# A change to a kernel

A Trainium2 kernel in Tile. Each change is traced through the code before it is run; then its result is given, and at the end why.

## The inputs

From the reference program:

~~~python
kernel_name = 'mk_conv_preact_d4_conv_nchw256_9f6c7f'
~~~

The reference program's inputs, by name, type and shape:

~~~text
x: float32 [4, 256, 64, 64]
L0_conv_conv_w: float32 [256, 256]
L0_conv_bn1_g: float32 [256]
L0_conv_bn1_b: float32 [256]
L0_conv_bn1_m: float32 [256]
L0_conv_bn1_v: float32 [256]
L0_conv_dw_w: float32 [256, 1, 3, 3]
L0_conv_dw_b: float32 [256]
L0_conv_dwbn_g: float32 [256]
L0_conv_dwbn_b: float32 [256]
L0_conv_dwbn_m: float32 [256]
L0_conv_dwbn_v: float32 [256]
L0_conv_off_w: float32 [72, 256]
L0_conv_off_b: float32 [72]
L0_conv_mask_w: float32 [36, 256]
L0_conv_mask_b: float32 [36]
L0_conv_inproj_w: float32 [256, 256]
L0_conv_inproj_b: float32 [256]
L0_conv_outproj_w: float32 [256, 256]
L0_conv_outproj_b: float32 [256]
L0_conv_bn2_g: float32 [256]
L0_conv_bn2_b: float32 [256]
L0_conv_bn2_m: float32 [256]
L0_conv_bn2_v: float32 [256]
L0_conv_se_down_w: float32 [64, 256]
L0_conv_se_down_b: float32 [64]
L0_conv_se_up_w: float32 [256, 64]
L0_conv_se_up_b: float32 [256]
L0_conv_fc1_w: float32 [1024, 256]
L0_conv_fc1_b: float32 [1024]
L0_conv_fc2_w: float32 [256, 1024]
L0_conv_fc2_b: float32 [256]
L1_conv_qkv_w: float32 [768, 256, 1, 1]
L1_conv_qkv_bn_scale: float32 [768]
L1_conv_qkv_bn_bias: float32 [768]
L1_conv_agg_dw_w: float32 [768, 1, 5, 5]
L1_conv_agg_dw_b: float32 [768]
L1_conv_agg_pw_w: float32 [768, 1, 1, 1]
L1_conv_agg_pw_b: float32 [768]
L1_conv_proj_w: float32 [256, 512, 1, 1]
L1_conv_proj_bn_scale: float32 [256]
L1_conv_proj_bn_bias: float32 [256]
L2_conv_weights: float32 [589824, 1]
L3_conv_theta_w: float32 [128, 256]
L3_conv_theta_b: float32 [128]
L3_conv_phi_w: float32 [128, 256]
L3_conv_phi_b: float32 [128]
L3_conv_g_w: float32 [128, 256]
L3_conv_g_b: float32 [128]
L3_conv_wz_w: float32 [256, 128]
L3_conv_wz_b: float32 [256]
~~~

## The kernel

This version passes the check below. Parts that the changes do not touch are left out, as marked.

~~~python
from contextlib import ExitStack
from functools import partial
from itertools import cycle
import concourse.bass as bass
import concourse.tile as tile
from concourse import mybir
from concourse.masks import make_identity
F32 = mybir.dt.float32
I32 = mybir.dt.int32
AF = mybir.ActivationFunctionType
ALU = mybir.AluOpType
AX = mybir.AxisListType
PSUM = bass.MemoryType.PSUM
DRAM = bass.MemoryType.DRAM
P = 128
N, C, H, W = 4, 256, 64, 64
HW = H * W
KT = C // P
NB = HW // 512
NT = HW // P
G, PT = 4, 9
Q = G * PT
CT = 8
NCH = NT // CT
RP, WR, UR, BR = 14, 4, 2, 16
RS, BP = RP * PT, RP * BR
BLOCKS = [(p0, min(BP, HW - p0)) for p0 in range(0, HW, BP)]
OB = 16
TY, TX = H + 2, W + 3
LEADS = 12, 14, 16, 18
SLOPE = 0.01
CONVOLVE, OFFSETS, BINARY = NB * 9 + 26, 60, 62
FEED = NB * 40 + 8
LINEAR, LAST = 930, 620
STEPS = 900
CONV, SECOND = NB * 22.5 + 11, 555
EPS_BN = 1e-5
EPS_GN = 1e-5
EPS_ATT = 1e-5
VEC = {}
# ... lines 41 to 50 left out
NVEC = _at
ROWS = {"inproj_b": (0, C), "offmask_b": (C, 3 * Q), "g_b": (C + 3 * Q, P)}
NROWS = C + 3 * Q + P
CON = {"bd": (0, P), "oh": (P, 16), "bx": (P + 16, Q), "by": (P + 16 + Q, CT * Q),
       "gi": (P + 16 + Q + CT * Q, Q), "sel": (P + 16 + 2 * Q + CT * Q, 4 * P),
       "own": (P + 16 + 2 * Q + CT * Q + 4 * P, OB)}
NCON = P + 16 + 2 * Q + CT * Q + 4 * P + OB
class Net:
    def __init__(self, ctx, tc, a, out):
        self.tc, self.nc, self.a, self.out, self.kept = tc, tc.nc, a, out, []
        e = ctx.enter_context
        self.cp = e(tc.tile_pool(name="const", bufs=1, side="left"))
        self.ps1 = e(tc.tile_pool(name="ps1", bufs=1, space=PSUM))
        self.mm = e(tc.tile_pool(name="mm", bufs=3, space=PSUM))
        self.banks, self.alone = cycle(["mm"]), False
        self.dp = e(tc.tile_pool(name="scratch", bufs=1, space=DRAM))
    def ps(self, name="ps"):
        tag = next(self.banks)
        return (self.mm if tag == "mm" else self.ps1).tile([P, 512], F32, name=name, tag=tag)
    def long(self):
        return self.ps1.tile([P, 512], F32, name="ps", tag=next(self.idle)) if self.alone else self.ps()
    def rsqrt(self, pool, v, eps, cols, name):
        nc = self.nc
        ve = pool.tile([P, cols], F32, name=name + "_ve")
        nc.vector.tensor_scalar(ve, v, eps, None, ALU.add)
        r = pool.tile([P, cols], F32, name=name + "_r")
        nc.scalar.activation(r, ve, AF.Sqrt)
        nc.vector.reciprocal(r, r)
        t = pool.tile([P, cols], F32, name=name + "_t")
# ... lines 80 to 84 left out
    def stats(self, st, x, b):
        for k in range(KT):
            self.nc.vector.bn_stats(st[:, k, b, :], x[:, k])
    def groupnorm(self, pool, st, name):
        nc = self.nc
        mv = pool.tile([P, KT, 2], F32, name=name + "_mv")
# ... lines 91 to 93 left out
        pg = self.ps(name + "_pg")
        nc.tensor.matmul(pg[:, 0:KT], self.bd8, mv[:, :, 0], start=True, stop=True)
        mg = pool.tile([P, KT], F32, name=name + "_mg")
        nc.vector.tensor_copy(mg, pg[:, 0:KT])
        d = pool.tile([P, KT], F32, name=name + "_d")
# ... lines 99 to 105 left out
        bi = pool.tile([P, KT], F32, name=name + "_bi")
# ... lines 107 to 109 left out
    def folded(self, pool, out, w, sc, bi, name):
        nc = self.nc
        n = w.shape[2] // P
        ps = self.ps(name + "_pb")
        for m in range(n):
            for k in range(KT):
                nc.tensor.matmul(ps[:, m:m + 1], w[:, k, m * P:(m + 1) * P], bi[:, k:k + 1], start=k == 0, stop=k == KT - 1)
        add = pool.tile([P, n], F32, name=name + "_add")
        nc.vector.tensor_copy(add, ps[:, 0:n])
        for k in range(KT):
            nc.scalar.activation(out[:, k], w[:, k], AF.Identity, scale=sc[:, k:k + 1])
        return add
    def block(self, pool, src, b, name, **more):
        t = pool.tile([P, KT, 512], F32, name=name, **more)
        self.nc.sync.dma_start(t, src[:, :, b * 512:(b + 1) * 512])
        return t
    def vec(self, name, i=0, n=1):
        at = VEC[name][0] + i
        return self.v[:, at:at + n]
    def con(self, name):
        at, n = CON[name]
        return self.cn[:, at:at + n]
    def row(self, name):
        at, n = ROWS[name]
        return self.rows[:, at:at + n]
    def depthwise(self, acc, src, w, k, rows, cols, r0, bias=None, step=lambda cost: cost, out=None):
        nc = self.nc
        for t in range(k * k):
# ... lines 138 to 148 left out
    def products(self, pool, acc, src, w, k, rows, cols, r0, bias, step):
        nc = self.nc
        for t in range(k * k):
            s = src[:, r0 + t // k:r0 + t // k + rows, t % k:t % k + cols]
            if t:
                m = pool.tile([P, rows, cols], F32, name="m", tag="product", bufs=3)
                nc.scalar.activation(m, s, AF.Copy, scale=w[:, t:t + 1])
                nc.gpsimd.tensor_tensor(acc, acc, m, ALU.add)
            else:
                nc.scalar.activation(acc, s, AF.Identity, bias=bias, scale=w[:, t:t + 1])
            yield step(0.5)
    def setup(self):
        nc, cp, a = self.nc, self.cp, self.a
        self.v = cp.tile([P, NVEC], F32, name="vec")
        nc.sync.dma_start(self.v, a["vec"])
        self.cn = cp.tile([P, NCON], F32, name="con")
        nc.sync.dma_start(self.cn, a["con"])
        self.rows = cp.tile([P, NROWS], F32, name="rows")
        nc.sync.dma_start(self.rows, a["rows"])
        self.ow = cp.tile([P, G, C], F32, name="ow")
        nc.sync.dma_start(self.ow, a["outproj_wT"])
        self.ident = cp.tile([P, P], F32, name="ident")
        make_identity(nc, self.ident)
        self.ones = cp.tile([P, P], F32, name="ones")
        nc.vector.memset(self.ones, 1.0)
        self.bd8 = cp.tile([P, P], F32, name="bd8")
# ... lines 175 to 177 left out
        sh = cp.tile([P, 6], F32, name="bn_sh")
# ... lines 179 to 188 left out
        self.low1 = cp.tile([P, 8], F32, name="low1")
        nc.vector.tensor_scalar(self.low1, self.vec("fc1_b", n=8), SLOPE, None, ALU.mult)
        self.b5 = cp.tile([P, 6], F32, name="b5")
        nc.vector.tensor_tensor(self.b5, self.vec("agg_dw_b", n=6), self.vec("agg_pw_w", n=6), ALU.mult)
        nc.vector.tensor_tensor(self.b5, self.b5, self.vec("agg_pw_b", n=6), ALU.add)
        self.zero = cp.tile([P, TX * 2], F32, name="zero")
# ... lines 195 to 205 left out
    def binarise(self):
        nc = self.nc
        parts = [(k, slice(t, t + 3)) for k in range(KT) for t in range(0, 9, 3)]
        with self.tc.tile_pool(name="bin", bufs=1, side="left") as sp, \
                self.tc.tile_pool(name="bin2", bufs=2, side="left") as bp:
            def real(part):
                k, t = part
                w = bp.tile([P, 3, C], F32, name="w")
                nc.sync.dma_start(w, self.a["w2T"][:, k, t])
                return w
            sums = sp.tile([P, 6, C], F32, name="sums")
            for i, part in enumerate(parts):
                w = real(part)
                yield 1
                t = bp.tile([P, 3, C], F32, name="t")
# ... lines 221 to 226 left out
            scale = sp.tile([P, C], F32, name="scale")
            nc.scalar.activation(scale, ps[:, 0:C], AF.Copy, scale=1.0 / (C * 9))
            yield 2
            for part in parts:
                w = real(part)
                yield 1
                t = bp.tile([P, 3, C], F32, name="t")
                s = bp.tile([P, 3, C], F32, name="s")
# ... lines 235 to 242 left out
                u = bp.tile([P, 4, C], F32, name="u")
# ... lines 244 to 251 left out
    def weights(self, pool):
        nc = self.nc
        w = {}
        for key, name, n in (("cw", "conv_wT", C), ("iw", "inproj_wT", C), ("mw", "offmask_wT", 3 * Q)):
            w[key] = pool.tile([P, KT, n], F32, name=key)
            nc.sync.dma_start(w[key], self.a[name])
        ps = self.ps()
        for m in range(KT):
            dg = pool.tile([P, P], F32, name=f"dg{m}")
# ... lines 261 to 265 left out
    def convolve(self, n, w, sp, bp, pads, used):
        nc, a = self.nc, self.a
        src = a["x"][n].rearrange("(k p) s -> p k s", p=P)
        st = sp.tile([P, KT, NB, 6], F32, name="st")
# ... lines 270 to 277 left out
        cw = sp.tile([P, KT, C], F32, name="cwf")
        sh = self.folded(sp, cw, w["cw"], sc, bi, "g0")
        nc.vector.tensor_tensor(sh, sh, self.sh[:, 0:KT], ALU.add)
        low = sp.tile([P, KT], F32, name="low")
# ... lines 282 to 295 left out
        later, now = {}, 0
        def after(lag, f, *args):
            later.setdefault(now + lag, []).append(partial(f, *args))
        def write(to, v):
            if n:
                nc.sync.dma_start(to, v)
            else:
                self.kept.append((to, v))
        def convolved(b, x, yb, m):
            ps = self.ps1.tile([P, 512], F32, name="cv", tag="vk")
            for k in range(KT):
                nc.tensor.matmul(ps, cw[:, k, m * P:(m + 1) * P], x[:, k], start=k == 0, stop=k == KT - 1)
            t = bp.tile([P, 512], F32, name="lk")
            after(1, lambda: nc.scalar.activation(t, ps, AF.Identity, bias=low[:, m:m + 1], scale=SLOPE))
            after(1, lambda: nc.vector.scalar_tensor_tensor(yb[:, m], ps, sh[:, m:m + 1], t, ALU.add, ALU.max))
            after(2, spread, b, yb, m)
        def spread(b, yb, m):
            self.spread({c: p[:, m] for c, p in own.items()}, rw(yb[:, m]), b, 1)
            if m:
                write(self.y_d[n][:, :, b * 512:(b + 1) * 512], yb)
                c, h = divmod(b, 2)
                for ready in [c - 1] * (b > 0 and not h) + [c] * (b == NB - 1):
                    pads.append((n, ready, own.pop(ready)))
        def projected(b, x, yb, xo, j2):
            ps = self.ps().rearrange("p (r o) -> p r o", o=C)
            for r in range(2):
                for h in range(2):
                    at = (4 * h + 2 * j2 + r) * W
                    for k in range(KT):
                        nc.tensor.matmul(ps[64 * h:64 * h + 64, r], yb[:, k, at:at + W], w["iw"][:, k], start=k == 0, stop=k == KT - 1)
            after(1, added, b, x, yb, xo, j2, ps)
# ... lines 327 to 342 left out
        def steps():
            last = None
            for b in range(NB + 1):
                if b < NB:
                    x = xs[b]
                    yb = bp.tile([P, KT, 512], F32, name="yc", bufs=3)
                for m in range(KT):
# ... lines 350 to 354 left out
                    if last:
                        if not m:
                            xo = bp.tile([P, G, 4, 64], F32, name="xo")
# ... lines 358 to 360 left out
        own, need = {}, {}
# ... lines 362 to 370 left out
    def shifts(self, first, last, mw, bp, pads, used):
        for i in range(first, last):
            while i >= len(pads):
                yield 0
            yield from self.offsets(*pads[i], mw, bp, used)
    def padded(self, pool, k, rows, pad, c, name="pad", **more):
        t = pool.tile([P, k, rows, W + 2 * pad], F32, name=name, **more)
        edges = [t[:, :, :, 0:pad], t[:, :, :, W + pad:]]
        edges += [t[:, :, 0:pad, pad:W + pad]] * (c == 0) + [t[:, :, rows - pad:, pad:W + pad]] * (c == NCH - 1)
        for v in edges:
            self.nc.vector.memset(v, 0.0)
        return t
    def spread(self, pads, v, b, pad, first=None):
        nc = self.nc
        c, h = divmod(b, 2)
        own = pads[c][:, pad + 8 * h:pad + 8 * h + 8, pad:W + pad]
        if first:
            first(own)
        else:
            nc.scalar.copy(own, v)
        if h and c + 1 < NCH:
            nc.scalar.copy(pads[c + 1][:, 0:pad, pad:W + pad], (own if first else v)[:, 8 - pad:8])
        if c and not h:
            nc.scalar.copy(pads[c - 1][:, 16 + pad:, pad:W + pad], (own if first else v)[:, 0:pad])
    def offsets(self, n, c, y, mw, bp, used):
        nc = self.nc
        t = bp.tile([P, KT, 1024], F32, name="t", bufs=1)
        for k in range(KT):
            acc = self.ps1.tile([P, 16, W], F32, name="agg", tag="agg")
# ... lines 400 to 406 left out
        off = bp.tile([P, CT, 2 * Q], F32, name="off")
        ml = bp.tile([P, CT, Q], F32, name="ml")
# ... lines 409 to 419 left out
    def coordinates(self, bp, n, c, off, ml):
        nc = self.nc
        M = CT * Q
        loc = bp.tile([P, 2, M], F32, name="loc")
# ... lines 424 to 429 left out
        li = bp.tile([P, 2, M], I32, name="li")
        nc.vector.tensor_copy(li, loc)
        f0 = bp.tile([P, 2, M], F32, name="f0")
        nc.vector.tensor_copy(f0, li)
        gt = bp.tile([P, 2, M], F32, name="gt")
# ... lines 435 to 439 left out
        t1 = bp.tile([P, M], F32, name="t1")
        nc.vector.scalar_tensor_tensor(t1, f0[:, 1], float(TX), f0[:, 0], ALU.mult, ALU.add)
        sd = bp.tile([P, CT, PT, G * 5], F32, name="sd")
# ... lines 443 to 448 left out
        mx = bp.tile([P, CT * G], F32, name="mx")
# ... lines 450 to 460 left out
        for xt, wx in ((0, w0[:, 0]), (1, loc[:, 0])):
            ax = bp.tile([P, M], F32, name="ax")
# ... lines 463 to 469 left out
    def sample(self, n, ssum):
        nc, sp = self.nc, self.sp
        table = self.tab[n].rearrange("g y x s c -> (g y x) (s c)")
        blocks, images, at, dp, dT, po, later = {}, {}, {}, {}, {}, {}, {}
        def halves(name):
            t = self.ps1.tile([P, 2, 256], F32, name=name, tag=name)
            return cycle([t[:, 0], t[:, 1]])
        accs, dps = halves("acc"), halves("dp")
        def load(b):
            p0, np_ = BLOCKS[b]
            whole, part = np_ // RP, np_ % RP
            nr = whole + (part > 0)
            sl = sp.tile([P, BR, G * 5], F32, name="sl")
            rows = self.s_d[n][p0 * PT:p0 * PT + nr * RS, :].rearrange("(r p) f -> p r f", p=RS)
            more = self.s_d[n][p0 * PT + RS:p0 * PT + (nr + 1) * RS, :].rearrange("(r p) f -> p r f", p=RS)
            nc.sync.dma_start(sl[0:RS, 0:nr], rows)
            nc.sync.dma_start(sl[RS:P, 0:nr], more[0:P - RS])
            rounds = [(r, RP) for r in range(whole)] + [(whole, part)] * (part > 0)
            blocks[b] = sl, rounds
        def weigh(b, r):
            sl, rounds = blocks[b]
            nu = min(WR, len(rounds) - r)
            wm = self.gp.tile([P, WR, 4 * G, OB], F32, name="wm")
            sh = [P, nu, 4 * G, OB]
            nc.vector.tensor_tensor(
                wm[:, 0:nu], self.con("own").unsqueeze(1).unsqueeze(1).to_broadcast(sh),
                sl[:, r:r + nu, G:].unsqueeze(3).to_broadcast(sh), ALU.mult)
            return wm
        def gathered(sl, wm, acc, r):
            r4, acc = r % WR, acc[:, r % UR * P:(r % UR + 1) * P]
            g = self.gp.tile([P, G, 256], F32, name="g", bufs=7)
            for i in range(G):
                nc.gpsimd.indirect_dma_start(
                    out=g[:, i, :], out_offset=None, in_=table,
                    in_offset=bass.IndirectOffsetOnAxis(ap=sl.bitcast(I32)[:, r, i:i + 1], axis=0))
            for x in range(2):
                for i in range(G):
                    nc.tensor.matmul(acc[32 * i:32 * i + 32, :], wm[:, r4, 4 * i + 2 * x:4 * i + 2 * x + 2, :],
                                     g[:, i, x * P:(x + 1) * P], start=x == 0, stop=x == 1)
        def moved(acc, nu, u):
            at[u] = sp.tile([P, UR, P], F32, name="at")
            nc.scalar.copy(at[u].rearrange("p v c -> p (v c)")[:, 0:nu * P], acc[:, 0:nu * P])
        def turned(nu, u):
            dp[u] = next(dps).rearrange("p (v g s o) -> p v g s o", v=UR, g=G, s=2)
            for v in range(nu):
                nc.tensor.transpose(dp[u][:, v].rearrange("p g s o -> p (g s o)"), at[u][:, v], self.ident)
        def spread(unit, b, u):
            if b not in dT:
                p0, np_ = BLOCKS[b]
                dT[b] = sp.tile([P, G, BP], F32, name="dT", bufs=1)
                images[b] = sp.tile([P, KT, BP], F32, name="yb")
# ... lines 521 to 530 left out
        def project(b, m):
            np_ = BLOCKS[b][1]
            po[m] = self.ps("po")
            for k in range(G):
                nc.tensor.matmul(po[m][:, 0:np_], self.ow[:, k, m * P:(m + 1) * P], dT[b][:, k, 0:np_], start=k == 0, stop=k == G - 1)
        def add(b, m):
            ym = images[b][:, m, 0:BLOCKS[b][1]]
            nc.vector.tensor_tensor(ym, po[m][:, 0:BLOCKS[b][1]], ym, ALU.add)
        def finish(b, m):
            p0, np_ = BLOCKS[b]
            ym = images[b][:, m, 0:np_]
            nc.scalar.activation(ym, ym, AF.Identity, bias=self.sh[:, 4 + m:5 + m],
                                 scale=self.inv[:, 4 + m:5 + m], accum_out=ssum[:, m, b:b + 1])
            if m == KT - 1:
                nc.sync.dma_start(self.x2_d[n][:, :, p0:p0 + np_], images[b][:, :, 0:np_])
# ... lines 546 to 577 left out
    def feedforward(self, n, ssum, st):
        nc, tc, a = self.nc, self.tc, self.a
        with tc.tile_pool(name=f"fa{n}", bufs=1, side="right") as sp, \
                tc.tile_pool(name=f"fb{n}", bufs=2, side="right") as bp:
            f1 = sp.tile([P, KT, 4 * C], F32, name="f1")
            nc.sync.dma_start(f1, a["fc1_wT"])
            f2 = sp.tile([P, 4 * KT, C], F32, name="f2")
            nc.sync.dma_start(f2, a["fc2_wT"])
            sd = sp.tile([P, KT, 64], F32, name="sd")
            nc.sync.dma_start(sd, a["se_down_wT"])
            su = sp.tile([64, C], F32, name="su")
            nc.sync.dma_start(su, a["se_up_wT"])
            mean = sp.tile([P, KT], F32, name="mean")
# ... lines 591 to 595 left out
            dn = sp.tile([64, 1], F32, name="dn")
            nc.scalar.activation(dn, ps[0:64, 0:1], AF.Relu, bias=self.vec("se_down_b")[0:64])
            yield 2
            ex = sp.tile([P, KT], F32, name="ex")
# ... lines 600 to 607 left out
            def leave():
                if waits:
                    waits.pop()()
            def hidden(hm, m, ps, t):
                nc.vector.scalar_tensor_tensor(hm[:, m], ps, self.vec("fc1_b", m), t, ALU.add, ALU.max)
            def total(b, m, ps, xy):
                nc.vector.tensor_tensor(xy[:, m], xy[:, m], ps, ALU.add)
                if m == KT - 1:
                    self.stats(st, xy, b)
                    nc.sync.dma_start(self.x3_d[n][:, :, b * 512:(b + 1) * 512], xy)
            for b in range(NB):
                x2 = self.block(bp, self.x2_d[n], b, "x2f")
                xy = self.block(bp, self.xy_d[n], b, "xyf")
                hm = bp.tile([P, 4 * KT, 512], F32, name="hm", bufs=1)
                for m in range(4 * KT):
# ... lines 623 to 625 left out
                    t = bp.tile([P, 512], F32, name="lk")
                    nc.scalar.activation(t, ps, AF.Identity, bias=self.low1[:, m:m + 1], scale=SLOPE)
                    leave()
                    waits.append(partial(hidden, hm, m, ps, t))
                    yield 2.5
                leave()
                for m in range(KT):
                    ps = self.ps()
                    for k in range(4 * KT):
                        nc.tensor.matmul(ps, f2[:, k, m * P:(m + 1) * P], hm[:, k], start=k == 0, stop=k == 4 * KT - 1)
                        if k % 4 == 3:
                            leave()
                            yield 5
                    waits.append(partial(total, b, m, ps, xy))
            leave()
    def layer1(self, n, st, st2):
# ... lines 642 to 644 left out
        with tc.tile_pool(name=f"la{n}", bufs=1, side="right") as sp, \
                tc.tile_pool(name=f"lb{n}", bufs=2, side="right") as bp:
            qw = sp.tile([P, KT, 3 * C], F32, name="qw")
            nc.sync.dma_start(qw, a["qkv_wT"])
            pw = sp.tile([P, 4, C], F32, name="pw")
# ... lines 650 to 655 left out
            ln = sp.tile([P, 4, P], F32, name="ln")
            ld = sp.tile([P, 4, 2, 32], F32, name="ld")
# ... lines 658 to 660 left out
            def step(cost, chains=False):
                nonlocal count
                count += chains
                if later and (not self.alone or count % 2 or not chains):
                    later.pop(0)()
                if chains:
                    if count % 8 == 6 if self.alone else count in LEADS:
                        next(made, None)
                    if count % 2 and aside:
                        next(aside, None)
                return cost
            sums = self.ps1.tile([P, 2, 2, P], F32, name="vk", tag="vk")
            ks = [sp.tile([P, 2, NB], F32, name=f"ks{t}") for t in range(2)]
            ready = []
            def rows():
                for t, tiles in enumerate(((2, 4), (3, 5), (0, 1))):
                    new = lambda c: [self.padded(bp, 1, 20, 2, c, f"pad{i}", bufs=room(3, 2)) for i in range(2)]
                    pads = {0: new(0)}
                    for b in range(NB):
# ... lines 680 to 684 left out
                        for i, m in enumerate(tiles):
# ... lines 686 to 690 left out
                            if t < 2:
                                v = bp.tile([P, 512], F32, name="v", tag=f"v{i}")
# ... lines 693 to 704 left out
            def aggregate(pd, i, name, done, relu=True, **more):
                acc = self.ps1.tile([P, 16, W], F32, name="agg", tag="agg")
                out = bp.tile([P, 16, W], F32, name=name, tag="ag", bufs=3)
                yield from self.depthwise(acc, pd, self.w5[:, i], 5, 16, W, 0, bias=self.b5[:, i:i + 1],
                                          step=lambda cost: step(cost, True), out=out)
                end(out, done, relu, **more)
            def products(pd, i, name, done, relu=True, **more):
                out = bp.tile([P, 16, W], F32, name=name, tag="av2", bufs=3)
                yield from self.products(bp, out, pd, self.w5[:, i], 5, 16, W, 0, self.b5[:, i:i + 1], lambda cost: cost)
                end(out, done, relu, **more)
            def end(out, done, relu, **more):
                if relu:
                    later.append(lambda: nc.scalar.activation(out, out, AF.Relu, **more))
                done(out)
            def outer(t, kind, kv, vv, first, last):
                at = [slice(i, i + 256) for i in range(0, kv.shape[1], 256)]
                kts = []
                def turned(cs):
                    pt = self.ps("pt").rearrange("p (s j c) -> p s j c", s=2, j=2)
                    for j in range(2):
                        nc.tensor.transpose(pt[:, 0, j], kv[:, cs][:, j * P:(j + 1) * P], self.ident)
                        nc.tensor.transpose(pt[:, 1, j], vv[:, cs][:, j * P:(j + 1) * P], self.ident)
                    kts.append(bp.tile([P, 2, 2, P], F32, name="kt", tag="kt", bufs=4))
                    nc.scalar.copy(kts[-1], pt)
                def added(i):
                    for j in range(2):
                        nc.tensor.matmul(sums[:, t, kind], kts[i][:, 0, j], kts[i][:, 1, j],
                                         start=first and i + j == 0, stop=last and i + 1 == len(at) and j == 1,
                                         skip_group_check=True)
                def both(i):
                    if i < len(at):
                        turned(at[i])
                    if i:
                        added(i - 1)
                later.extend(partial(both, i) for i in range(len(at) + 1))
            def summed(t):
                for kind in range(2):
                    j = 2 * kind + t
                    nc.vector.tensor_tensor(ln[:, j], sums[:, t, kind], self.con("bd"), ALU.mult)
                    kk = sp.tile([P, 1], F32, name=f"kk{j}")
                    nc.vector.tensor_reduce(kk, ks[t][:, kind, 0:(NB, NCH)[kind]], AX.X, ALU.add)
                    for h in range(2):
                        nc.vector.tensor_scalar(ld[:, j, h, 16 * h:16 * h + 16], self.con("oh"), kk, None, ALU.mult)
            def output(c, qp, aq):
                qh = [[q[:, 2 + 8 * h:10 + 8 * h, 2:W + 2] for q in qp] + [v[:, 8 * h:8 * h + 8, :] for v in aq] for h in range(2)]
                rd, xv, ot = [], [], {}
                def dens():
                    pd = self.ps("den")
                    for h in range(2):
                        for j in range(4):
                            nc.tensor.matmul(pd[32 * j:32 * j + 32], ld[:, j, h], qh[h][j], start=h == 0, stop=h == 1)
                    rd.append(bp.tile([P, 512], F32, name="rd", tag="v1"))
                    nc.vector.tensor_scalar(rd[0], pd, EPS_ATT, None, ALU.add)
                    nc.vector.reciprocal(rd[0], rd[0])
                def head(h, j):
                    if not j:
                        xv.append(self.block(bp, self.x3_d[n], 2 * c + h, "xq", bufs=1))
                    pn = self.ps("num")
                    nc.tensor.matmul(pn, ln[:, j], qh[h][j], start=True, stop=True)
                    hs, i = slice(64 * (j // 2), 64 * (j // 2) + 64), 2 * h + j % 2
                    pb = self.ps("rden")
                    nc.tensor.matmul(pb, self.con("sel")[hs, i * P:(i + 1) * P], rd[0][hs], start=True, stop=True)
                    ot[h, j] = bp.tile([P, 512], F32, name="ot", tag="kt", bufs=4)
                    nc.scalar.copy(ot[h, j], pn)
                    nc.vector.tensor_tensor(ot[h, j], ot[h, j], pb, ALU.mult)
                def proj(h, m):
                    b, x = 2 * c + h, xv[h]
                    ps = self.ps()
                    for j in range(4):
                        nc.tensor.matmul(ps, pw[:, j, m * P:(m + 1) * P], ot[h, j], start=j == 0, stop=j == 3)
                    r = bp.tile([P, 512], F32, name="pr", tag="v0")
                    nc.scalar.activation(r, ps, AF.Relu, bias=self.vec("proj_b", m), scale=self.vec("proj_s", m))
                    nc.vector.tensor_tensor(x[:, m], x[:, m], r, ALU.add)
                    if m == KT - 1:
                        self.stats(st2, x, b)
                        nc.sync.dma_start(self.x4_d[n][:, :, b * 512:(b + 1) * 512], x)
                later.append(dens)
                for h in range(2):
                    later.extend([partial(head, h, j) for j in range(4)] + [partial(proj, h, m) for m in range(KT)])
            def chains():
                for _ in range(3 * NCH):
                    while not ready:
                        next(made)
                        yield None
                    t, tiles, c, pd = ready.pop(0)
                    got = {}
                    def done(i, v, t=t, c=c, pd=pd, got=got):
                        got[i] = v
                        if len(got) < 2:
                            return
                        if t == 2:
                            return output(c, pd, [got[0], got[1]])
                        outer(t, 1, fl(got[0]), fl(got[1]), False, c == NCH - 1)
                        if c == NCH - 1:
                            later.append(partial(summed, t))
                    for i, m in enumerate(tiles):
                        more = {} if t == 2 or i else {"accum_out": ks[t][:, 1, c:c + 1]}
                        yield pd[i], m, ("ak", "av")[i], partial(done, i), t == 2 or not i, more
            made, number = rows(), 0
            if self.alone:
# ... lines 805 to 808 left out
            def chain():
                while not (args := next(every)):
                    yield step(3)
                return args
            while number < 6 * NCH:
                count = 0 if not self.alone and number % 2 == 0 else count
                *args, more = yield from chain()
                if self.alone:
# ... lines 817 to 824 left out
                else:
                    yield from aggregate(*args, **more)
                    number += 1
            while later:
                yield step(4)
    def layer2(self, n, st, st3, side="left"):
        nc, tc = self.nc, self.tc
        with tc.tile_pool(name=f"ca{n}", bufs=1, side=side) as sp, \
                tc.tile_pool(name=f"cb{n}", bufs=2, side=side) as bp:
            w = sp.tile([P, KT, 3, 4, C], F32, name="w2")
# ... lines 835 to 837 left out
            def normed(b):
                lo, hi = max(8 * b - 1, 0), min(8 * b + 9, H)
                xp = bp.tile([P, KT, 10, W + 2], F32, name="xp", bufs=1)
                for v in [xp[:, :, :, 0:1], xp[:, :, :, W + 1:]] + [xp[:, :, 0:1, 1:W + 1]] * (b == 0) \
                        + [xp[:, :, 9:10, 1:W + 1]] * (b == NB - 1):
                    nc.vector.memset(v, 0.0)
                for k in range(KT):
                    v = xp[:, k, lo - 8 * b + 1:hi - 8 * b + 1, 1:W + 1]
                    nc.sync.dma_start(v, self.x4_d[n][:, k, lo * W:hi * W].rearrange("p (r w) -> p r w", w=W))
                    nc.scalar.activation(v, v, AF.Identity, bias=bi[:, k:k + 1], scale=sc[:, k:k + 1])
                d = xp.rearrange("p k r (x d) -> p k r x d", d=2)
                return [d[:, :, :, c // 2:c // 2 + W // 2, c % 2] for c in range(4)]
            def parts(d):
                v = bp.tile([P, 4, KT, 10, W // 2], F32, name="xd")
                add(v[:, 0], d[0], d[2], ALU.subtract)
                add(v[:, 1], d[1], d[3], ALU.subtract)
                yield
                add(v[:, 2], d[1], d[2])
                add(v[:, 3], d[2], d[1], ALU.subtract)
                yield v
            def leave(b, m, half, ps, xv):
                y = xv[:, m].rearrange("p (q d) -> p d q", d=2)
                if not half:
                    nc.vector.tensor_tensor(y, y, ps, ALU.add)
                    return
                nc.vector.tensor_tensor(y, y, ps[:, 0:1].to_broadcast([P, 2, 256]), ALU.add)
                nc.vector.tensor_tensor(y[:, 0], y[:, 0], ps[:, 1], ALU.add)
                nc.vector.tensor_tensor(y[:, 1], y[:, 1], ps[:, 1], ALU.subtract)
                if m == KT - 1:
                    self.stats(st3, xv, b)
                    nc.sync.dma_start(self.x5_d[n][:, :, b * 512:(b + 1) * 512], xv)
# ... lines 869 to 871 left out
            for b in range(NB):
                v, xv = d, self.block(bp, self.x4_d[n], b, "x4")
                ahead = iter(())
                for m in range(KT):
                    for half in range(2):
                        ps = self.long().rearrange("p (e q) -> p e q", e=2)
                        for i in range(12):
# ... lines 879 to 881 left out
                            if i % 3 == 2:
# ... lines 883 to 889 left out
                                yield 1.4
                        before.append(partial(leave, b, m, half, ps, xv))
            before.pop()()
    def layer3(self, n, st, wide=False):
        nc, tc, a = self.nc, self.tc, self.a
        M = HW // 4
        with tc.tile_pool(name=f"na{n}", bufs=1, side="left") as sp, \
                tc.tile_pool(name=f"nb{n}", bufs=2, side="left") as bp:
            tw = sp.tile([P, KT, P], F32, name="tw")
            nc.sync.dma_start(tw, a["theta_wT"])
            fw = sp.tile([P, KT, P], F32, name="fw")
            nc.sync.dma_start(fw, a["phi_wT"])
            gw = sp.tile([P, KT, P], F32, name="gw")
            nc.sync.dma_start(gw, a["g_wT"])
            ww = sp.tile([P, C], F32, name="ww")
            nc.sync.dma_start(ww, a["wz_wT"])
            sc, bi = yield from self.groupnorm(sp, st, "g3")
            sc1 = sp.tile([P, KT], F32, name="sc1")
            nc.vector.tensor_scalar(sc1, sc, 1.0, None, ALU.add)
            bi1 = sp.tile([P, KT], F32, name="bi1")
            nc.vector.tensor_tensor(bi1, bi, self.vec("wz_b", n=2), ALU.add)
            bb = sp.tile([P, KT, P], F32, name="bb")
# ... lines 912 to 915 left out
            gb = sp.tile([P, P], F32, name="gb")
# ... lines 917 to 922 left out
            for k in range(KT):
                nc.scalar.activation(gw[:, k], gw[:, k], AF.Identity, scale=sc[:, k:k + 1])
            th = sp.tile([P, HW], F32, name="th")
            ph = sp.tile([P, M], F32, name="ph")
            gt = sp.tile([P, 8, P], F32, name="gt")
            def first(b):
                x = self.block(bp, self.x5_d[n], b, "x5", tag="pT")
                ps = self.ps()
                for k in range(KT):
                    nc.tensor.matmul(ps, tw[:, k], x[:, k], start=k == 0, stop=k == KT - 1)
                nc.scalar.activation(th[:, b * 512:(b + 1) * 512], ps, AF.Identity, bias=tb)
                m1 = bp.tile([P, KT, 256], F32, name="m1", tag="pe")
                v = x.rearrange("p k (x d) -> p k x d", d=2)
                nc.vector.tensor_tensor(m1, v[:, :, :, 0], v[:, :, :, 1], ALU.max)
                v = m1.rearrange("p k (r d x) -> p k r d x", d=2, x=W // 2)
                xq = bp.tile([P, KT, P], F32, name="xq", tag="m2")
                nc.vector.tensor_tensor(xq.rearrange("p k (r x) -> p k r x", x=W // 2),
                                        v[:, :, :, 0], v[:, :, :, 1], ALU.max)
                return xq
            def then(b, xq):
                ps = self.ps()
                for k in range(KT):
                    nc.tensor.matmul(ps[:, 0:P], fw[:, k], xq[:, k], start=k == 0, stop=k == KT - 1)
                for k in range(KT):
                    nc.tensor.matmul(ps[:, P:2 * P], xq[:, k], gw[:, k], start=k == 0, stop=k == KT - 1)
                nc.scalar.activation(ph[:, b * P:(b + 1) * P], ps[:, 0:P], AF.Identity, bias=fb)
                nc.vector.tensor_tensor(gt[:, b], ps[:, P:2 * P], gb, ALU.add)
            xq = None
            for b in range(NB + 1):
                last, xq = xq, first(b) if b < NB else None
                yield 3 if xq is not None else 0.5
                if last is not None:
                    then(b - 1, last)
                    yield 3
            tv = th.rearrange("p (n j) -> p j n", j=NT)
            for b in range(NB):
                m2 = bp.tile([P, 512], F32, name="m2")
                for j in range(4):
                    if not wide:
                        s = [self.ps("s") for _ in range(2)]
                    elif j % 2:
                        s = self.ps1.tile([P, 2, 512], F32, name="s", tag="agg")
                        s = [s[:, i] for i in range(2)]
                    else:
                        s = [self.ps1.tile([P, 512], F32, name="s", tag=tag) for tag in ("acc", "dp")]
                    mx = bp.tile([P, 3], F32, name="mx3")
                    for i in range(2):
                        nc.tensor.matmul(s[i], tv[:, 4 * b + j], ph[:, i * 512:(i + 1) * 512], start=True, stop=True)
                        nc.vector.tensor_reduce(mx[:, i:i + 1], s[i], AX.X, ALU.max)
                    nc.vector.tensor_scalar(mx[:, 2:3], mx[:, 0:1], mx[:, 1:2], -1.0, ALU.max, ALU.mult)
                    yield 1.5
                    pe = bp.tile([P, M], F32, name="pe")
                    den = bp.tile([P, 3], F32, name="den3")
                    for i in range(2):
                        nc.scalar.activation(pe[:, i * 512:(i + 1) * 512], s[i], AF.Exp, bias=mx[:, 2:3], accum_out=den[:, i:i + 1])
                    yield 2
                    nc.vector.tensor_tensor(den[:, 2:3], den[:, 0:1], den[:, 1:2], ALU.add)
                    nc.vector.reciprocal(den[:, 2:3], den[:, 2:3])
                    pT = bp.tile([P, 8, P], F32, name="pT")
                    for i in range(2):
                        pt = self.ps("pt").rearrange("p (m t) -> p m t", t=P)
                        for m in range(4):
                            nc.tensor.transpose(pt[:, m], pe[:, (4 * i + m) * P:(4 * i + m + 1) * P], self.ident)
                        nc.scalar.copy(pT[:, 4 * i:4 * i + 4], pt)
                    yield 3
                    ps = self.ps()
                    for m in range(8):
                        nc.tensor.matmul(ps[:, 0:P], pT[:, m], gt[:, m], start=m == 0, stop=m == 7)
                    nc.vector.tensor_scalar(m2[:, j * P:(j + 1) * P], ps[:, 0:P], den[:, 2:3], None, ALU.mult)
                    yield 3
                r = self.block(bp, self.x5_d[n], b, "r5", bufs=1)
                for k in range(KT):
                    ps = self.ps()
                    nc.tensor.matmul(ps, ww[:, k * P:(k + 1) * P], m2, start=True, stop=True)
                    nc.scalar.activation(r[:, k], r[:, k], AF.Identity, bias=bi1[:, k:k + 1], scale=sc1[:, k:k + 1])
                    nc.vector.tensor_tensor(r[:, k], r[:, k], ps, ALU.add)
                nc.sync.dma_start(self.out[n, :, b * 512:(b + 1) * 512].rearrange("(k p) s -> p k s", p=P), r)
    def run(self):
        self.setup()
        tile = lambda name, shape: self.cp.tile(shape, F32, name=name)
        ssum = [tile(f"ssum{n}", [P, KT, len(BLOCKS)]) for n in range(N)]
        st = {i: [tile(f"st{i}{n}", [P, KT, NB, 6]) for n in range(2)] for i in (1, 2, 3)}
        feed = lambda n: self.feedforward(n, ssum[n], st[1][n % 2])
        linear = lambda n: self.layer1(n, st[1][n % 2], st[2][n % 2])
        conv = lambda n, side="left": self.layer2(n, st[2][n % 2], st[3][n % 2], side)
        pooled = lambda n, wide=False: self.layer3(n, st[3][n % 2], wide)
        def second(n):
            yield from conv(n)
            yield from pooled(n)
        def beside(steps, number, *works):
            spent, open_ = [0] * len(works), set(range(len(works)))
            def advance(share):
                for j in sorted(open_):
                    work, total, lo, hi = works[j]
                    while j in open_ and lo <= share and spent[j] < total * (share - lo) / (hi - lo) or share >= hi:
                        cost = next(work, None)
                        if cost is None:
                            open_.discard(j)
                        if not cost:
                            break
                        spent[j] += cost
# ... lines 1024 to 1028 left out
        E = mybir.EngineType
        ordered = lambda: self.tc.manual_schedule(engines={E.PE, E.DVE, E.Activation, E.Pool})
        behind = lambda n: [(feed(n), FEED, 0, 0.2), (linear(n), LINEAR, 0.2, 1)]
        with self.tc.tile_pool(name="gather", bufs=2, side="left") as self.gp, \
                self.tc.tile_pool(name="samp", bufs=2, side="left") as self.sp:
            with self.tc.tile_pool(name="pw", bufs=1, side="right") as wp, \
                    self.tc.tile_pool(name="pa", bufs=1, side="right") as sp, \
                    self.tc.tile_pool(name="pb", bufs=2, side="right") as bp:
# ... lines 1037 to 1052 left out
        self.banks = cycle(["mm", "mm", "mm", "vk"])
        for _ in pooled(N - 1, True):
            pass
def build(tc, a, out):
    with ExitStack() as ctx:
        Net(ctx, tc, a, out).run()
def arrays(x, **w):
    import numpy as np
    l0, l1, l3 = "L0_conv_", "L1_conv_", "L3_conv_"
    asc = np.ascontiguousarray
    def lhsT(m):
        o, i = m.shape
        return asc(m.T.reshape(i // P, P, o).transpose(1, 0, 2))
    def cols(v):
        return v.reshape(-1, P).T
    perm = np.arange(3 * C).reshape(32, 3, 8).transpose(1, 0, 2).ravel()
    bn = ("bn1", "dwbn", "bn2")
    vec = {f"bn_{s}": np.concatenate([cols(w[f"{l0}{k}_{s}"]) for k in bn], 1) for s in "gvbm"}
    for k in ("dw_b", "outproj_b", "fc1_b", "fc2_b", "se_up_b"):
        vec[k] = cols(w[l0 + k])
    vec["se_down_b"] = np.concatenate([w[l0 + "se_down_b"], np.zeros(64, np.float32)])[:, None]
    vec["qkv_s"] = cols(w[l1 + "qkv_bn_scale"][perm])
    vec["qkv_b"] = cols(w[l1 + "qkv_bn_bias"][perm])
    for k in ("agg_dw_b", "agg_pw_w", "agg_pw_b"):
        vec[k] = cols(w[l1 + k].reshape(-1)[perm])
    vec["proj_s"] = cols(w[l1 + "proj_bn_scale"])
    vec["proj_b"] = cols(w[l1 + "proj_bn_bias"])
    for k in ("theta_b", "phi_b", "wz_b"):
        vec[k] = cols(w[l3 + k])
    vec["dw3"] = w[l0 + "dw_w"].reshape(KT, P, 9).transpose(1, 0, 2).reshape(P, -1)
    vec["dw5"] = w[l1 + "agg_dw_w"].reshape(3 * C, 25)[perm].reshape(6, P, 25).transpose(1, 0, 2).reshape(P, -1)
    assert all(vec[k].shape == (P, n) for k, (_, n) in VEC.items())
    p, q = np.arange(P), np.arange(Q)
    d = 6 * np.arange(3) - 6
    point = q % PT
    con = {
        "bd": p[:, None] // 8 == p[None] // 8,
        "oh": p[:, None] // 8 == np.arange(16)[None],
        "bx": p[:, None] % W + d[point // 3][None],
        "by": (p[:, None, None] // W + 2 * np.arange(CT)[None, :, None] + d[point % 3][None, None]).reshape(P, -1),
        "gi": np.broadcast_to((q // PT) * TY * TX + TX + 1, (P, Q)),
        "own": p[:, None] // PT == np.arange(OB)[None],
        "sel": (p[:, None, None, None] % 64 == 32 * np.arange(2)[None, None, :, None] + 16 * np.arange(2)[None, :, None, None]
                + p[None, None, None] // 8).reshape(P, -1),
    }
    rows = np.concatenate([w[l0 + "inproj_b"], w[l0 + "off_b"], w[l0 + "mask_b"], w[l3 + "g_b"]])
    return {
        "x": asc(x.reshape(x.shape[0], C, HW)),
        "vec": asc(np.concatenate([vec[k] for k in VEC], 1)),
        "con": asc(np.concatenate([con[k] for k in CON], 1).astype(np.float32)),
        "rows": asc(np.broadcast_to(rows, (P, NROWS))),
        "conv_wT": lhsT(w[l0 + "conv_w"]),
        "inproj_wT": lhsT(w[l0 + "inproj_w"]),
        "offmask_wT": lhsT(np.concatenate([w[l0 + "off_w"], w[l0 + "mask_w"]])),
        "outproj_wT": asc(np.tile(w[l0 + "outproj_w"].T.reshape(G, 64, C).transpose(1, 0, 2), (2, 1, 1))),
        "se_down_wT": lhsT(w[l0 + "se_down_w"]),
        "se_up_wT": asc(w[l0 + "se_up_w"].T),
        "fc1_wT": lhsT(w[l0 + "fc1_w"]),
        "fc2_wT": lhsT(w[l0 + "fc2_w"]),
        "qkv_wT": lhsT(w[l1 + "qkv_w"].reshape(3 * C, C)[perm]),
        "proj_wT": lhsT(w[l1 + "proj_w"].reshape(C, 2 * C)),
        "w2T": asc(w["L2_conv_weights"].reshape(C, KT, P, 9).transpose(2, 1, 3, 0)),
        "theta_wT": lhsT(w[l3 + "theta_w"]),
        "phi_wT": lhsT(w[l3 + "phi_w"]),
# ... lines 1117 to 1119 left out
def kernel(**inputs):
    import numpy as np
    import concourse.bacc as bacc
    from concourse.bass_utils import run_bass_kernel_spmd
    sent = arrays(**{k: np.asarray(v) for k, v in inputs.items()})
    nc = bacc.Bacc("TRN2", target_bir_lowering=False, num_devices=1)
    a = {k: nc.dram_tensor(f"in_{k}", v.shape, mybir.dt.from_np(v.dtype), kind="ExternalInput").ap()
         for k, v in sent.items()}
    out = nc.dram_tensor("out", (N, C, HW), F32, kind="ExternalOutput").ap()
    with tile.TileContext(nc) as tc:
        build(tc, a, out)
    r = run_bass_kernel_spmd(nc, [{f"in_{k}": v for k, v in sent.items()}], core_ids=[0])
    return r.results[0]["out"].reshape(N, C, H, W)
~~~

## The check

Each version is built for the chip and then run in the instruction-level simulator with its race detector on. The run must end, and the outputs must be finite and agree with the reference within bounds. A version can fail by a data race, a semaphore race, a deadlock, NaN or inf, wrong values, a read of memory that it has not written, or a refusal by the build. The simulator fills memory that was never written with NaN and refuses most reads of bytes that still belong to an earlier tile. Tile gives a tile its slot at its first write; tiles of one tag take their slots in the order in which the code first writes them, while other ready work may be reordered; a deadlock over slots is found when the kernel is built.

## Change 1, to the kernel above

~~~diff
--- before.py
+++ after.py
@@ -52,9 +52,9 @@
 ROWS = {"inproj_b": (0, C), "offmask_b": (C, 3 * Q), "g_b": (C + 3 * Q, P)}
 NROWS = C + 3 * Q + P
 CON = {"bd": (0, P), "oh": (P, 16), "bx": (P + 16, Q), "by": (P + 16 + Q, CT * Q),
-       "gi": (P + 16 + Q + CT * Q, Q), "sel": (P + 16 + 2 * Q + CT * Q, 4 * P),
-       "own": (P + 16 + 2 * Q + CT * Q + 4 * P, OB)}
-NCON = P + 16 + 2 * Q + CT * Q + 4 * P + OB
+       "gi": (P + 16 + Q + CT * Q, Q), "sel": (P + 16 + 2 * Q + CT * Q, 2 * P),
+       "own": (P + 16 + 2 * Q + CT * Q + 2 * P, OB)}
+NCON = P + 16 + 2 * Q + CT * Q + 2 * P + OB
 class Net:
     def __init__(self, ctx, tc, a, out):
         self.tc, self.nc, self.a, self.out, self.kept = tc, tc.nc, a, out, []
@@ -756,22 +756,27 @@
                     rd.append(bp.tile([P, 512], F32, name="rd", tag="v1"))
                     nc.vector.tensor_scalar(rd[0], pd, EPS_ATT, None, ALU.add)
                     nc.vector.reciprocal(rd[0], rd[0])
-                def head(h, j):
-                    if not j:
+                def head(h, s, j):
+                    if not (s or j):
                         xv.append(self.block(bp, self.x3_d[n], 2 * c + h, "xq", bufs=1))
-                    pn = self.ps("num")
-                    nc.tensor.matmul(pn, ln[:, j], qh[h][j], start=True, stop=True)
-                    hs, i = slice(64 * (j // 2), 64 * (j // 2) + 64), 2 * h + j % 2
-                    pb = self.ps("rden")
-                    nc.tensor.matmul(pb, self.con("sel")[hs, i * P:(i + 1) * P], rd[0][hs], start=True, stop=True)
-                    ot[h, j] = bp.tile([P, 512], F32, name="ot", tag="kt", bufs=4)
-                    nc.scalar.copy(ot[h, j], pn)
-                    nc.vector.tensor_tensor(ot[h, j], ot[h, j], pb, ALU.mult)
+                    two = lambda v: v.rearrange("p (i s) -> p i s", i=2)
+                    pn, pb = two(self.ps("num")), two(self.ps("rden"))
+                    for i in range(2):
+                        nc.tensor.matmul(pn[:, i], ln[:, j + i], qh[h][j + i][:, 4 * s:4 * s + 4], start=True, stop=True)
+                    for i in range(2):
+                        hs = slice(32 * (j + i), 32 * (j + i) + 32)
+                        nc.tensor.matmul(pb[:, i], self.con("sel")[hs, h * P:(h + 1) * P], rd[0][hs, 256 * s:256 * s + 256],
+                                         start=True, stop=True)
+                    ot[h, s, j] = bp.tile([P, 2, 256], F32, name="ot", tag="kt", bufs=4)
+                    nc.scalar.copy(ot[h, s, j], pn)
+                    nc.vector.tensor_tensor(ot[h, s, j], ot[h, s, j], pb, ALU.mult)
                 def proj(h, m):
                     b, x = 2 * c + h, xv[h]
                     ps = self.ps()
-                    for j in range(4):
-                        nc.tensor.matmul(ps, pw[:, j, m * P:(m + 1) * P], ot[h, j], start=j == 0, stop=j == 3)
+                    for s in range(2):
+                        for j in range(4):
+                            nc.tensor.matmul(ps[:, 256 * s:256 * s + 256], pw[:, j, m * P:(m + 1) * P],
+                                             ot[h, s, j - j % 2][:, j % 2], start=j == 0, stop=j == 3)
                     r = bp.tile([P, 512], F32, name="pr", tag="v0")
                     nc.scalar.activation(r, ps, AF.Relu, bias=self.vec("proj_b", m), scale=self.vec("proj_s", m))
                     nc.vector.tensor_tensor(x[:, m], x[:, m], r, ALU.add)
@@ -780,7 +785,7 @@
                         nc.sync.dma_start(self.x4_d[n][:, :, b * 512:(b + 1) * 512], x)
                 later.append(dens)
                 for h in range(2):
-                    later.extend([partial(head, h, j) for j in range(4)] + [partial(proj, h, m) for m in range(KT)])
+                    later.extend([partial(head, h, s, j) for s in range(2) for j in (0, 2)] + [partial(proj, h, m) for m in range(KT)])
             def chains():
                 for _ in range(3 * NCH):
                     while not ready:
@@ -1092,8 +1097,7 @@
         "by": (p[:, None, None] // W + 2 * np.arange(CT)[None, :, None] + d[point % 3][None, None]).reshape(P, -1),
         "gi": np.broadcast_to((q // PT) * TY * TX + TX + 1, (P, Q)),
         "own": p[:, None] // PT == np.arange(OB)[None],
-        "sel": (p[:, None, None, None] % 64 == 32 * np.arange(2)[None, None, :, None] + 16 * np.arange(2)[None, :, None, None]
-                + p[None, None, None] // 8).reshape(P, -1),
+        "sel": (p[:, None, None] % 32 == 16 * np.arange(2)[None, :, None] + p[None, None] // 8).reshape(P, -1),
     }
     rows = np.concatenate([w[l0 + "inproj_b"], w[l0 + "off_b"], w[l0 + "mask_b"], w[l3 + "g_b"]])
     return {
~~~

### Trace

1. The diff, hunk by hunk.
 - `CON`/`NCON`: "sel" shrinks from 4*P to 2*P columns. "own" and the total move down by 2*P. This touches the const tile `con` and its input array.
 - `head(h, s, j)`: replaces `head(h, j)`. It uses two PSUM tiles through `self.ps`, each viewed [P, 2, 256], with two `pn` matmuls and two `pb` matmuls. The selector and `rd` operands now cover 32 partitions instead of 64. `ot` (tag "kt", bufs=4) becomes [P, 2, 256], keyed (h, s, j).
 - `proj`: two groups of four matmuls, each over 256 columns of one bank.
 - `later.extend`: s in 0,1 and j in 0,2, then the two `proj` items.
 - `arrays`: "sel" is built with three axes.

2. Offsets of `con`. With Q=36 and CT=8, CT*Q=288. "bd" takes 0..127, "oh" 128..143, "bx" 144..179, "by" 180..467, "gi" 468..503, "sel" 504..759 and "own" 760..775. NCON = 128+16+72+288+256+16 = 776. The new array for "sel" broadcasts [P,1,1], [1,2,1] and [1,1,P] to [P,2,P], which reshapes to 256 columns. The concatenation follows the order of `CON`, so widths and places agree. Readers of "own" go through `self.con("own")`, which takes the new offset.

3. Does the new selector pick the right denominator row? `summed` writes "oh" into `ld[:, j, h, 16*h:16*h+16]`. `dens` writes `pd[32*j:32*j+32]`, summed over h. Row 32j+16h+g therefore holds the denominator of half h, tile j, group g. The zeros that the other 16 columns of `ld` need are set in lines left out, and the change does not alter that need.
 The old test was p%64 == 32*(j%2)+16h+m//8 over 64 rows. The new one is p%32 == 16h+m//8 over rows 32(j+i)..32(j+i)+31. For h=1, j+i=3 and m=40 it picks p%32=21, row 117 = 96+16+5. The old slice 64..127 with i=3 picked p%64=53, also row 117. The values agree.

4. Shapes and indices in `head`. `qh[h][j+i]` is [P, 8, 64]. The slice `4*s:4*s+4` gives [P, 4, 64], 256 elements, against `pn[:, i]` of 256. Trips run (h=0,s=0,j=0), (0,0,2), (0,1,0), (0,1,2), then two `proj`, then h=1 the same way. j+i covers 0..3 each time. For s=1, `rd[0][hs, 256:512]` matches rows 4..7 of the same half. `ot[h, s, j]` receives i=0 and i=1 as tiles j and j+1.

5. `proj` reads `ot[h, s, j - j % 2][:, j % 2]`. For j=0,1,2,3 the keys are 0,0,2,2 and the halves 0,1,0,1, all written by the four heads of that h. The first group into `ps[:, 0:256]` ends with j=3 before the start=True of columns 256:512. That start clears the bits of the whole bank, but the first sum is complete and the bits are not data. Nothing later accumulates onto it, so the sum survives.

6. Slots of tag "kt". Before, four `ot` tiles of 2 KiB were made per h; now there are four of 2*256*4 = 2 KiB per h. `proj` for both m reads them before the next h's heads in `later`. The `later` list still has 1+2*6 = 13 items. "xq" is loaded once per h, when s and j are both 0, so `xv[h]` exists. No new wait on a slot arises.

7. Order of `pn` and `pb`. Both tiles are taken first, and `pn` is written before `pb`, in the order of the calls. `nc.scalar.copy` reads `pn`; VectorE reads `pb` with SBUF `ot`, one PSUM input only. Shapes are all [P, 2, 256]. That is legal.

8. Row position of the new `pb` operands. Both operands start at 32*(j+i), with 32 partitions: 0, 32, 64 or 96. The Trainium skill's TensorE page allows tile rows at 0/32/64/96, and lhsT and rhs start at the same partition. Output starts at partition 0 with M=128. The operand is legal by that rule.

9. What do the two `pb` matmuls share? In the first trip, h=0, s=0, j=0:
 - i=0: `sel[0:32]` with `rd[0][0:32, 0:256]`, into `pb[:, 0]`, bytes 0..1023 of the bank, all four quadrants.
 - i=1: `sel[32:64]` with `rd[0][32:64, 0:256]`, into `pb[:, 1]`, bytes 1024..2047 of the same bank, all four quadrants.

 `self.ps` hands out [P, 512] F32, exactly 2 KiB, hence one bank. The matmuls use different row tiles (0 and 32) and are adjacent on the TensorE queue. The columns are disjoint, but a bank conflict is counted by bank × quadrant.

10. Is anything between them? The loop `for i in range(2)` emits one matmul after the other with no wait. Both are on TensorE, so Tile adds queue order only. Matmuls start and complete in program order, yet row tiles run concurrently in the array, starting about 4 ns apart. A 256-column matmul streams for over 100 ns, so the two write windows overlap. The Trainium skill's PSUM page states that two TensorE writes from different row tiles of one tiling mode into one bank × quadrant raise `PSUM_COLLISION`, at 4 or more fp32 columns. Software has to order them, and here nothing does.

11. Did the old form have this pair? It issued one 64-row matmul into its own `pb` tile per head, so no bank received two row tiles side by side. The new `pn` pair uses all 128 rows for both writes, as do the `dens` and `proj` matmuls, so those do not create row tiles. The second trip (j=2) repeats the pair with rows 64 and 96 in another bank. The last trip (h=1, s=1, j=2) does the same. All four heads of each h carry the conflict, on every chunk c of every image.

12. Weighing. Values, offsets, slots and accumulation groups hold. The fault is the pair of `pb[:, i]` writes from row tiles 32j and 32(j+1) into one bank with no ordering. It does not depend on scheduling, since the pair is adjacent in issue. It is first met in the first `head` after `dens` of image 0. The forecast is a PSUM bank conflict reported as a data race. The remaining doubt is whether the simulator models concurrent row tiles.

Verdict before the run: it fails with a data race (chance of passing: 17 in 100).

### Result

The version failed with a data race.

~~~text
PsumBankConflict: PSUM bank conflict (core 0): PE WRITE(rden_19497) and the earlier PE WRITE(rden_19497) both use PSUM bank 6, partitions 0-31, and nothing orders them: the earlier instruction is PE instruction #6628 and engine PE is only synchronized with PE instructions through #6611. PSUM collision: two Tensor Engine matmuls from different row tiles (stationary operands at SBUF partitions 0 and 32, tiling mode 32x128) write the same PSUM bank quadrant (partitions 0-127 and 0-127) without ordering. The PE array runs different row tiles of one tiling mode concurrently; on trn2 this is NRT error 1004 (PSUM_COLLISION) at 4 or more fp32 columns per matmul and silently wrong sums at 1-2 columns.
Prior Instruction I-19500 :  PE Matmult wait:S[DVE_49]>=2024 out=[dt.float32@rden_19497_set:[[512, 128], [1, 256]]] in=[dt.float32@rd_19460_set:[[512, 32], [1, 256]], dt.float32@con_68_set+504:[[776, 32], [1, 128]]] start_tensor_calc=True stop_tensor_calc=True tile_size=(32, 128) tile_position=(0, 0) 
Current Instruction I-19501 :  PE Matmult out=[dt.float32@rden_19497_set+256:[[512, 128], [1, 256]]] in=[dt.float32@rd_19460_set+16384:[[512, 32], [1, 256]], dt.float32@con_68_set+25336:[[776, 32], [1, 128]]] start_tensor_calc=True stop_tensor_calc=True tile_size=(32, 128) tile_position=(32, 0)  update:S[PE_49]+=2
~~~

## Trying a fix

Steps 9 and 10 found it: I-19500 and I-19501 are the `pb[:, 0]` and `pb[:, 1]` matmuls, row tiles 0 and 32, both in rden_19497, bank 6. PE #6628 is the first, and PE is synchronized only through #6611. A wait between the two is missing.

~~~diff
--- before.py
+++ after.py
@@ -764,11 +764,11 @@
                     for i in range(2):
                         nc.tensor.matmul(pn[:, i], ln[:, j + i], qh[h][j + i][:, 4 * s:4 * s + 4], start=True, stop=True)
+                    ot[h, s, j] = bp.tile([P, 2, 256], F32, name="ot", tag="kt", bufs=4)
+                    nc.scalar.copy(ot[h, s, j], pn)
                     for i in range(2):
                         hs = slice(32 * (j + i), 32 * (j + i) + 32)
                         nc.tensor.matmul(pb[:, i], self.con("sel")[hs, h * P:(h + 1) * P], rd[0][hs, 256 * s:256 * s + 256],
                                          start=True, stop=True)
-                    ot[h, s, j] = bp.tile([P, 2, 256], F32, name="ot", tag="kt", bufs=4)
-                    nc.scalar.copy(ot[h, s, j], pn)
-                    nc.vector.tensor_tensor(ot[h, s, j], ot[h, s, j], pb, ALU.mult)
+                        nc.vector.tensor_tensor(ot[h, s, j][:, i], ot[h, s, j][:, i], pb[:, i], ALU.mult)
                 def proj(h, m):
                     b, x = 2 * c + h, xv[h]
~~~

The VectorE product of `pb[:, 0]` now stands between the two matmuls. Tile orders accesses of two engines to one bank of a tile even at disjoint columns, so the second matmul waits for that product, which waits for the first matmul. Each head still takes two PSUM tiles and one "kt" tile, so the `self.banks` cycle and slot counts stay. The new TensorE wait reaches back only to earlier-issued work. The main doubt is whether bank ordering covers these disjoint halves. Chance of passing: 86 in 100.

The patched version passed the check.

The run confirms the forecast: with the product of `pb[:, 0]` between the two matmuls, TensorE is ordered through VectorE, although the halves share no column. It also confirms the outputs and the slots; the patched version was not run on a chip. The patch cures the fault and keeps the 2*P "sel" and the paired heads. It gives up the single product over `pb` and any overlap of the second `pb` matmul with the copy of `pn`. Separate PSUM tiles were not tried.

## Why change 1 failed

The deciding rule is in the Trainium skill's PSUM page: different row tiles of one tiling mode must not write one bank and quadrant unordered, and neither disjoint columns nor TensorE queue order helps. Before the change, one 64-row matmul filled each `pb` tile, so no pair existed. A chip would be harmed: at 256 fp32 columns, above the threshold of 4, that page has error 1004 measured on trn2.

The trace in hindsight. The forecast of the trace was right, and steps 9 and 10 decided it. The recounts agree: NCON is 776, "sel" starts at 504, and the second operand's offset is 32*776+504 = 25336, as in the message; `rd` is at 32*512 = 16384. The failing run settles step 12's doubt: the simulator does model concurrent row tiles. The values argued in steps 3 to 5 were not settled by that run, but the patched version keeps the selector, indices and `proj` groups, and its outputs agree with the reference. That also bears out the zeros of `ld`, for which step 3 leans on left-out lines.

To carry over. When a change splits a matmul's contraction rows into smaller partition slices, list the start partitions of the matmuls that nothing orders, adjacent or not, and the PSUM bank and quadrants each writes. Different row tiles of one tiling mode that write one bank and quadrant need separate PSUM tiles or an ordering, even when their columns are disjoint.
